# A change to a kernel

A Trainium2 kernel in raw Bass. Each change is traced through the code before it is run; then its result is given, and at the end why.

## The inputs

From the reference program:

~~~python
kernel_name = 'mk_seq_preln_d2_jaxref_r8_7f4aa4'
~~~

The reference program's inputs, by name, type and shape:

~~~text
L0_attn_inputs: float32 [2, 1024, 128]
L0_attn_W_qkv: float32 [128, 4096]
L0_attn_W_out: float32 [2048, 128]
L0_ffn_w_gate: int32 [384, 128]
L0_ffn_w_up: int32 [384, 128]
L0_ffn_w_down: int32 [128, 384]
L1_attn_Wq: float32 [128, 1024]
L1_attn_Wk: float32 [128, 1024]
L1_attn_Wv: float32 [128, 1024]
L1_attn_Wo: float32 [1024, 128]
L1_attn_bo: float32 [128]
L1_ffn_gate_w: float32 [8, 128]
L1_ffn_w1: float32 [8, 128, 128]
L1_ffn_b1: float32 [8, 128]
L1_ffn_w2: float32 [8, 128, 128]
L1_ffn_b2: float32 [8, 128]
~~~

## The kernel

This version passes the check below. Parts that the changes do not touch are left out, as marked.

~~~python
import numpy as np
import concourse.bass as bass
from concourse import mybir
from contextlib import ExitStack
F32 = mybir.dt.float32
F32R = mybir.dt.float32r
I32 = mybir.dt.int32
ALU = mybir.AluOpType
ACT = mybir.ActivationFunctionType
AX = mybir.AxisListType
P = 128
C = 128
BATCH = 2
SEQ = 1024
TOK = BATCH * SEQ
NT = TOK // P
QT = SEQ // P
D = 64
KVH = 16
FH = 384
E = 8
# ... lines 22 to 27 left out
LANES = 4
# ... lines 29 to 31 left out
class Core:
    def __init__(self, nc, ctx):
        self.nc = nc
        def sb(name, shape, dt=F32):
            return ctx.enter_context(nc.sbuf_tensor(name, shape, dt))
        def ps(name, cols):
            return ctx.enter_context(nc.psum_tensor(name, [P, cols], F32))
        self.x = sb("x", [P, NT, C])
# ... lines 40 to 42 left out
        self.S = [self.scores[:, 0:1024], self.scores[:, 1024:2048]]
# ... lines 44 to 47 left out
def wait(eng, sem, value):
    if isinstance(value, int) and value <= 0:
        return
    eng.wait_ge(sem, value)
class Norm:
    def __init__(self, core, ctx):
        nc = core.nc
        self.core = core
        def sb(n, shape, dt=F32):
# ... lines 57 to 64 stand in the diff
        self.xh = sb("xh", [P, TOK], F32R)
        self.xl = sb("xl", [P, TOK], F32R)
        self.last_out = [None, None]
# ... lines 68 to 73 left out
        self.std_ready = sem("std_ready")
        self.scaled = sem("scaled")
        self.xn_ready = sem("xn_ready")
# ... lines 77 to 82 stand in the diff
        if G // 4 % 2 == 0 or G % 4 == 3:
            return self.core.TP[G % 2][:]
        if G % 4 == 0:
            return self.core.S[0][:, 0:512]
# ... lines 87 to 91 left out
    def stats(self, dve, G):
        nc, s = self.core.nc, self.cols(G)
        self.then(dve, nc.vector.reduce_sum(self.sum[:, s], self.core.x[:, s, :], axis=AX.X))
        nc.vector.tensor_scalar(self.neg_mean[:, s], self.sum[:, s], -1.0 / C, None, ALU.mult)\
            .then_inc(self.mean_ready, 1)
    def variance(self, dve, G):
        s = self.cols(G)
        dve.wait_ge(self.squared, G + 1)
        self.core.nc.vector.tensor_scalar(self.var[:, s], self.squares[:, s], 1.0 / C, EPS, ALU.mult, ALU.add)\
            .then_inc(self.var_ready, 1)
    def scale(self, dve, G):
# ... lines 103 to 107 left out
        self.then(dve, nc.vector.tensor_scalar(self.tmp[:, s], self.tmp[:, s], -0.5, 1.5, ALU.mult, ALU.add))
        nc.vector.tensor_tensor(self.rstd[:, s], self.rstd[:, s], self.tmp[:, s], ALU.mult).then_inc(self.scaled, 1)
    def apply(self, eng, G):
        s = self.cols(G)
        eng.wait_ge(self.scaled, G + 1)
        wait(eng, self.turned, G - 2)
# ... lines 114 to 117 left out
    def rest(self, dve, G):
        g = slice(G % 4 * 512, (G % 4 + 1) * 512)
        dve.wait_ge(self.rounded, G + 1)
        self.core.nc.vector.tensor_tensor(self.xl[:, g], self.bank(G), self.xh[:, g].bitcast(F32), ALU.subtract)\
            .then_inc(self.split, 1)
# ... lines 123 to 134 left out
    def round(self, act, G):
# ... lines 136 to 138 left out
        self.core.nc.scalar.activation(out, self.bank(G), ACT.Copy).then_inc(self.rounded, 1)
    def turn(self, pe, G):
        pe.wait_ge(self.xn_ready, G + 1)
        if G == 15:
            pe.wait_ge(self.rounded, G)
        elif G // 4 % 2 == 0:
            wait(pe, self.split, G - 1)
        elif G == 7:
            pe.wait_ge(self.split, G)
        for n in range(LANES):
            last = self.core.nc.tensor.transpose(self.bank(G)[:, n * P:(n + 1) * P], self.xn[G % 3][:, n, :],
                                                 self.core.ident[:])
        last.then_inc(self.turned, 1)
class AttentionMemory:
    def __init__(self, core, ctx):
        def sb(n, shape, dt=F32):
            return ctx.enter_context(core.nc.sbuf_tensor(f"att_{n}", shape, dt))
        self.V = sb("V", [P, NT, KVH * D])
        self.rel = sb("rel", [P, SEQ])
        self.raw = [sb(f"raw{k}", [P, 2, P]) for k in range(2)]
        self.w_hi = [sb(f"w_hi{k}", [P, 2, P], F32R) for k in range(2)]
        self.w_lo = [sb(f"w_lo{k}", [P, 2, P], F32R) for k in range(2)]
        self.w_o = [sb(f"w_o{k}", [P, C]) for k in range(2)]
class Attention:
    def __init__(self, core, ctx, name, memory, norm, group, nq, w_q, w_k, w_out, slopes, ffn):
        nc = core.nc
        self.core, self.nq, self.name = core, nq, name
        self.norm, self.group, self.ffn = norm, group, ffn
        self.xh, self.xl = norm.xh, norm.xl
        self.V, self.rel, self.raw = memory.V, memory.rel, memory.raw
        self.w_hi, self.w_lo, self.w_o = memory.w_hi, memory.w_lo, memory.w_o
        self.w_q, self.w_k, self.w_out, self.slopes = w_q, w_k, w_out, slopes
        self.alibi = slopes is not None
        self.shared = nq == 2
        self.pairs = nq * KVH // 2
        self.units = BATCH * self.pairs
        self.n = self.units * QT
        self.count_projections()
        def sem(n):
            return ctx.enter_context(nc.semaphore(f"{name}_{n}"))
        self.raw_loaded = [sem(f"raw_loaded{k}") for k in range(2)]
# ... lines 180 to 186 stand in the diff
        self.dve_moved = sem("dve_moved")
        self.scored = sem("scored")
# ... lines 189 to 196 stand in the diff
        self.normed = sem("normed")
        self.count_ring()
        norm.last_out[group // 8] = self.ring_fills.index(self.fill["out", self.n // 4 - 1])
    def loop_memory(self, ctx):
        nc, name = self.core.nc, self.name
        def sb(n, shape, dt=F32):
            return ctx.enter_context(nc.sbuf_tensor(f"{name}_{n}", shape, dt))
        self.Qh0, self.Ql0 = ([sb(f"{n}{k}", [P, 512], F32R) for k in range(2)] for n in ("Qh0", "Ql0"))
# ... lines 205 to 210 stand in the diff
        self.recip = sb("recip", [P, 2, 4])
        self.PT = [sb(f"PT{g}", [P, 2, 4 * (g + 1), 512]) for g in range(2)]
        self.o_sb = [sb(f"o_sb{i}", [P, 512]) for i in range(2)]
    def place(self, u):
        if self.shared:
            return u // 4 * 2 + u % 2, u // 2 % 2
# ... lines 217 to 244 stand in the diff
        return self.K1[u % 2 if self.shared else 0]
    def split_of(self, u, m):
        if m % 2 == 0:
# ... lines 248 to 258 stand in the diff
        e = s - LAG - 4
        q, part = e // 4, e % 4
        if not 0 <= q < self.n // 4 or (q % 2 == 0 and part % 2):
            return None, ()
        return q, (range(0, 2), range(2, 3), range(3, 5), range(5, 8))[part] if q % 2 else (part, part + 1)
# ... lines 264 to 271 left out
    def count_ring(self):
        self.fill, self.emptied, self.at, self.before, self.ring_fills = {}, [], [], [], []
        done = {"act": 0, "dve": 0}
        def add(key, engine, spare=None):
            r = self.fill[key] = len(self.emptied)
            done[engine] += 1
            self.emptied.append((engine, done[engine]))
            n = len(self.ring_fills)
            self.at.append(self.core.ring[n % 3][:] if spare is None else spare)
            self.before.append(self.ring_fills[n - 3] if spare is None and n >= 3 else None)
            if spare is None:
                self.ring_fills.append(r)
        for s in self.steps():
            e = s - LAG
            for c in self.chunks(e):
                add(("turn", e, c, 0), "act")
                add(("turn", e, c, 1), "dve", self.spare(s) if c == 1 else None)
            if (q := self.outed(s)) is not None:
                add(("out", q), "dve")
    def spare(self, s):
        return self.core.S[(1, 0, 1)[s % QT]][:, 512:1024] if s % QT < 3 else None
    def bank(self, r):
        return self.at[r]
    def wait_emptied(self, eng, r):
        engine, count = self.emptied[r]
        wait(eng, self.act_moved if engine == "act" else self.dve_moved, count)
    def wait_free(self, pe, r):
        if self.before[r] is not None:
            self.wait_emptied(pe, self.before[r])
    def last_turn(self, e, half):
        return self.fill["turn", e, self.chunks(e)[-1], half]
    def load(self, sp, p):
        raw, loaded = self.raw[p % 2], self.raw_loaded[p % 2]
        sp.dma_start(raw[:, 0, :], self.w_q[:, p * P:(p + 1) * P]).then_inc(loaded, 16)
        if self.shared:
            if p % 2 == 0:
                sp.dma_start(raw[:, 1, :], self.w_k[:, p * D:(p + 2) * D]).then_inc(loaded, 16)
        else:
            for half in range(2):
                sp.dma_start(raw[:, 1, half * D:(half + 1) * D],
                             self.w_k[:, (2 * p + half) * D:(2 * p + half + 1) * D]).then_inc(loaded, 16)
    def load_first(self, sp):
        self.load(sp, 0)
        self.load(sp, 1)
        self.load_out(sp, 0)
        self.load_out(sp, 1)
# ... lines 318 to 335 stand in the diff
                            sp.wait_ge(self.filled, self.fill["out", 2 * self.last_unit(p - 2) + 1] + 1)
                            self.load_out(sp, p)
                    for p in (u // 2 + 2, u // 2 + 3):
                        if p < self.pairs:
# ... lines 340 to 342 left out
        for p in range(2, self.pairs):
            sp.wait_ge(self.w_ready, p - 1)
            self.load(sp, p)
            sp.wait_ge(self.filled, self.fill["out", 2 * self.last_unit(p - 2) + 1] + 1)
            self.load_out(sp, p)
    def pool_weights(self, pool, p):
        nc, k = self.core.nc, p % 2
        keyed = not self.shared or p % 2 == 0
        pool.wait_ge(self.raw_loaded[k], (48 if not self.shared else 32 if keyed else 16) * (p // 2 + 1))
        if self.alibi:
            for h in range(2):
                cols = self.raw[k][:, 0, h * D:(h + 1) * D]
                nc.gpsimd.tensor_scalar(cols, cols, 1.0 / float(self.slopes[2 * p + h]), 0.0, ALU.mult, ALU.add)\
# ... lines 356 to 364 stand in the diff
    def gpsimd(self, pool):
        nc = self.core.nc
        def norm(e):
            nk = (e % QT + 1) * P
            wait(pool, self.recip_done, e + 1)
            for h in range(2):
                p = self.prob[h][e % 4][:, 0:nk]
                nc.gpsimd.tensor_scalar(p, p, self.recip[:, h, e % 4:e % 4 + 1], 0.0, ALU.mult, ALU.add)\
# ... lines 373 to 386 stand in the diff
            nc.gpsimd.iota(self.rel[:], pattern=[[8, SEQ]], base=-8 * (SEQ - P), channel_multiplier=-8,
                           allow_small_or_imprecise_dtypes=True).then_inc(ready, 1)
        else:
            nc.gpsimd.memset(self.rel[:], 0.0).then_inc(ready, 1)
        pool.wait_ge(ready, count + 1)
        nc.gpsimd.affine_select(out=self.rel[:], in_=self.rel[:], compare_op=ALU.is_ge, fill=MASKED,
# ... lines 393 to 410 stand in the diff
            nc.tensor.matmul(out, self.w_hi[k][:, part, :], self.xh[:, tok], start=True, stop=False)
            nc.tensor.matmul(out, self.w_lo[k][:, part, :], self.xh[:, tok], start=False, stop=False)
            nc.tensor.matmul(out, self.w_hi[k][:, part, :], self.xl[:, tok], start=False, stop=True)\
                .then_inc(self.projects, 1)
# ... lines 415 to 433 stand in the diff
                    i = j - lead * h
                    if not 0 <= i < len(products):
                        continue
# ... lines 437 to 444 stand in the diff
                    if i == len(products) - 1:
                        mm.then_inc(self.scored, 1)
        def wait_spare(s):
            u, t = s // QT, s % QT
# ... lines 449 to 455 stand in the diff
            rs = [self.fill["turn", e, c, half] for half in range(2)]
            tiles = range(4 * c, min(4 * c + 4, e % QT + 1))
            for h in range(2):
                wait(pe, self.normed, 2 * e + h + 1)
                for k in tiles:
                    for half in range(2):
                        if h == 0 and k == tiles[0]:
                            self.wait_free(pe, rs[half])
                            if half == 1 and c == 1 and e % QT >= 5:
                                wait_spare(e + LAG)
                        rows, col = slice(half * D, (half + 1) * D), (h * len(tiles) + k - tiles[0]) * D
                        mm = nc.tensor.transpose(self.bank(rs[half])[:, col:col + D],
                                                 self.prob[h][e % 4][rows, k * P:(k + 1) * P], core.ident[rows, rows])
                        if h == 1 and k == tiles[-1]:
                            mm.then_inc(self.filled, 1)
        def values(q, k):
            u, g = q // 2, q % 2
            p, b = self.place(u)
            if k == 0:
                for half in range(2):
                    self.wait_emptied(pe, self.last_turn(4 * q + 3, half))
                wait(pe, self.o_copied, q)
                if q == 0 and self.ffn is not None:
                    wait(pe, self.ffn.copied, 3)
            lo = max(0, k - 4 * g) * P
            for h in range(2):
                j = p if self.nq == 2 else 2 * p + h
                mm = nc.tensor.matmul(core.O[h * D:(h + 1) * D, lo:512], self.V[:, b * QT + k, j * D:(j + 1) * D],
                                      self.PT[g][:, h, k, lo:512], start=(k == 0), stop=(k == 4 * g + 3))
            if k == 4 * g + 3:
                mm.then_inc(self.valued, 1)
        def out(q):
# ... lines 488 to 491 left out
            r = self.fill["out", q]
            self.wait_free(pe, r)
            for k in range(4):
                mm = nc.tensor.matmul(self.bank(r)[:, k * C:(k + 1) * C], self.o_sb[q % 2][:, k * P:(k + 1) * P],
# ... lines 496 to 502 stand in the diff
            if 0 in turns:
                turn(e, 0)
            if s < n:
                scores(s)
# ... lines 507 to 517 stand in the diff
            if self.ffn is not None and 3 <= s <= 5:
                self.ffn.turn(pe, s - 3)
            if s == n + 6:
                self.norm.turn(pe, self.group)
        last = self.ring_fills.index(self.fill["out", n // 4 - 1])
        for g in (1, 2):
            self.wait_emptied(pe, self.ring_fills[last + g - 3])
# ... lines 525 to 535 stand in the diff
            if e >= 4:
                wait(act, self.recip_done, e - 3)
            p = self.prob[h][e % 4]
            nc.scalar.activation(p[:, 0:nk], p[:, 0:nk], ACT.Exp, bias=self.neg_max[:, h, e % 4:e % 4 + 1], scale=-1.0,
                                 accum_out=self.row_sum[:, h, e % 4:e % 4 + 1]).then_inc(self.exped, 1)
        def move(e, c):
            t, r = e % QT, self.fill["turn", e, c, 0]
            nk, q0 = min(4, t + 1 - 4 * c), (t % 4) * P
            wait(act, self.filled, r + 1)
            if t % 4 == 0:
                wait(act, self.valued, e // 4 - 1)
            nc.scalar.activation(self.PT[t // 4][:, :, 4 * c:4 * c + nk, q0:q0 + D],
# ... lines 548 to 554 stand in the diff
                move(s - LAG, 0)
# ... lines 556 to 568 stand in the diff
                if q >= 2:
                    wait(act, self.filled, self.fill["out", q - 2] + 1)
                nc.scalar.activation(self.o_sb[q % 2][:], core.O[:], ACT.Copy).then_inc(self.o_copied, 1)
            if self.ffn is not None and 3 <= s <= 5:
                self.ffn.copy(act, s - 3)
            self.norm_scalar(act, s - n)
    def norm_scalar(self, act, late):
        norm, G = self.norm, self.group
# ... lines 577 to 580 left out
        if late == 2:
            norm.square(act, G + 1, range(2, LANES))
# ... lines 583 to 586 left out
        if late == 6:
            norm.round(act, G)
            if self.ffn is not None:
# ... lines 590 to 601 stand in the diff
            wait(dve, self.scored, 2 * s + h + 1)
            if s >= 4:
                wait(dve, self.filled, self.last_turn(s - 4, 1) + 1)
# ... lines 605 to 607 left out
            nc.vector.tensor_tensor_reduce(
                out=self.prob[h][s % 4][:, 0:nk], in0=core.S[h][:, 0:nk], in1=self.rel[:, SEQ - nk:SEQ],
                scale=-slope / 8, scalar=3e38, op0=ALU.add, op1=ALU.min,
                accum_out=self.neg_max[:, h, s % 4:s % 4 + 1]).then_inc(self.maxed, 1)
        def move(e, c):
            t, r = e % QT, self.fill["turn", e, c, 1]
            nk, q0 = min(4, t + 1 - 4 * c), (t % 4) * P + D
# ... lines 615 to 617 left out
            nc.vector.tensor_copy(self.PT[t // 4][:, :, 4 * c:4 * c + nk, q0:q0 + D],
                                  self.bank(r)[:, 0:2 * nk * D].rearrange("p (h k q) -> p h k q", h=2, q=D))\
                .then_inc(self.dve_moved, 1)
        def recip(e):
            wait(dve, self.exped, 2 * e + 2)
            if e >= 4:
                wait(dve, self.normed, 2 * (e - 4) + 2)
            i = e % 4
            nc.vector.reciprocal(self.recip[:, :, i:i + 1], self.row_sum[:, :, i:i + 1]).then_inc(self.recip_done, 1)
        def add(q):
            u, g = q // 2, q % 2
            r, i = self.fill["out", q], self.place(u)[1] * QT + 4 * g
            wait(dve, self.filled, r + 1)
            if q >= 4:
                wait(dve, self.dve_moved, self.emptied[self.fill["out", q - 4]][1])
# ... lines 633 to 645 stand in the diff
            if s < n:
                most(s, 0)
                most(s, 1)
            if 1 in turns:
# ... lines 650 to 657 stand in the diff
        if late == 0:
            norm.variance(dve, G)
        if late == 2:
            norm.variance(dve, G + 1)
        for g in {-5: (0,), 1: (1,), 2: (2,)}.get(late, ()):
            wait(dve, self.dve_moved, self.emptied[self.fill["out", self.n // 4 - 4 + g]][1])
# ... lines 664 to 671 left out
class FeedForward:
    NF = FH // P
    SCALE = float(np.float32(1.0 / 127.0))
    def __init__(self, core, ctx, w_gate, w_up, w_down):
        nc = core.nc
        self.core = core
        self.sources = [w_gate.rearrange("(n f) c -> f n c", f=P), w_up.rearrange("(n f) c -> f n c", f=P),
                        w_down.rearrange("c (n f) -> c n f", f=P)]
        self.w_T = [ctx.enter_context(nc.sbuf_tensor(f"ffn_w_T{k}", [P, self.NF, P], F32 if k == 2 else F32R))
                    for k in range(3)]
        self.loaded = ctx.enter_context(nc.semaphore("ffn_loaded"))
        self.plain = ctx.enter_context(nc.semaphore("ffn_plain"))
        self.turned = ctx.enter_context(nc.semaphore("ffn_turned"))
        self.copied = ctx.enter_context(nc.semaphore("ffn_copied"))
# ... lines 686 to 697 left out
    def turn(self, pe, k):
# ... lines 699 to 704 left out
    def copy(self, act, k):
        act.wait_ge(self.turned, k + 1)
        self.core.nc.scalar.activation(self.w_T[k][:], self.core.O[:, 0:FH].rearrange("p (n c) -> p n c", c=P),
                                       ACT.Copy).then_inc(self.copied, 1)
class Values:
    def __init__(self, core, ctx, att, w_v):
        nc, name = core.nc, att.name
        self.core, self.att, self.w_v = core, att, w_v
        def sem(n):
            return ctx.enter_context(nc.semaphore(f"{name}_{n}"))
# ... lines 715 to 721 left out
    def split(self, pool):
        nc = self.core.nc
        pool.wait_ge(self.wv_loaded, 16)
        for half in range(2):
            cols = slice(512 * half, 512 * half + 512)
            nc.gpsimd.tensor_copy(self.wvh[:, cols], self.wv[:, cols]).then_inc(self.wv_hi, 1)
            pool.wait_ge(self.wv_hi, half + 1)
            nc.gpsimd.tensor_tensor(self.wvl[:, cols], self.wv[:, cols], self.wvh[:, cols].bitcast(F32), ALU.subtract)\
                .then_inc(self.wv_lo, 1)
    def split_hi(self, act):
        act.wait_ge(self.wv_loaded, 16)
        for half in range(2):
            cols = slice(512 * half, 512 * half + 512)
            self.core.nc.scalar.activation(self.wvh[:, cols], self.wv[:, cols], ACT.Copy).then_inc(self.wv_hi, 1)
    def split_lo(self, dve):
        for half in range(2):
            cols = slice(512 * half, 512 * half + 512)
            dve.wait_ge(self.wv_hi, half + 1)
            self.core.nc.vector.tensor_tensor(self.wvl[:, cols], self.wv[:, cols], self.wvh[:, cols].bitcast(F32),
                                              ALU.subtract).then_inc(self.wv_lo, 1)
    def product(self, pe, t):
        nc, att = self.core.nc, self.att
        if t % LANES == 0:
            pe.wait_ge(att.norm.split, att.group - 4 + t // LANES + 1)
# ... lines 746 to 748 left out
        xh, xl = att.xh[:, t * P:(t + 1) * P], att.xl[:, t * P:(t + 1) * P]
        for half in range(2):
            cols = slice(512 * half, 512 * half + 512)
            if t == 0:
                pe.wait_ge(self.wv_lo, half + 1)
            out = self.core.S[t % 2][:, cols]
# ... lines 755 to 758 left out
    def act_move(self, act, t):
        act.wait_ge(self.done, t + 1)
        self.core.nc.scalar.activation(self.att.V[:, t, 0:512], self.core.S[t % 2][:, 0:512], ACT.Copy)\
            .then_inc(self.by_act, 1)
    def dve_move(self, dve, t):
        dve.wait_ge(self.done, t + 1)
        self.core.nc.vector.tensor_copy(self.att.V[:, t, 512:1024], self.core.S[t % 2][:, 512:1024])\
            .then_inc(self.by_dve, 1)
def busy(core, times):
    for _ in range(times):
        core.nc.tensor.transpose(core.O[:, 0:P], core.ident[:], core.ident[:])
def begin(core, norm, att, x_in, w_v, gate_w, gwT):
    nc = core.nc
    with ExitStack() as ctx:
        val = Values(core, ctx, att, w_v)
        def sem(n):
            return ctx.enter_context(nc.semaphore(f"begin_{n}"))
        x_loaded = [sem(f"x_loaded{g}") for g in range(4)]
# ... lines 777 to 784 stand in the diff
            for g in range(4):
                if g == 2:
# ... lines 787 to 791 left out
            att.load_first(sp)
        @block.gpsimd
        def _(pool):
# ... lines 795 to 797 left out
            nc.gpsimd.affine_select(out=core.ident[:], in_=core.ident[:], compare_op=ALU.not_equal,
                                    fill=1.0, base=0, pattern=[[-1, P]], channel_multiplier=1)\
                .then_inc(const_ready, 1)
            att.distances(pool, const_step, 2)
            norm.apply(pool, 2)
            att.pool_weights(pool, 0)
            norm.apply(pool, 3)
            att.pool_weights(pool, 1)
        @block.vector
        def _(dve):
# ... lines 808 to 841 left out
        def _(act):
# ... lines 843 to 851 left out
            nc.scalar.activation(gwT[:], core.PJ[:, 0:E], ACT.Copy).then_inc(gw_copied, 1)
# ... lines 853 to 870 left out
        def _(pe):
# ... lines 872 to 875 left out
            norm.turn(pe, 0)
            for t in range(NT):
                val.product(pe, t)
                if t in (1, 5, 9):
                    norm.turn(pe, 1 + t // 4)
def loop(core, att):
    nc = core.nc
# ... lines 883 to 888 stand in the diff
        @block.sync
        def _(sp):
            if att.ffn is not None:
                att.ffn.load(sp)
            att.sync(sp)
        @block.gpsimd
        def _(pool):
            att.gpsimd(pool)
        @block.scalar
        def _(act):
            att.scalar(act)
        @block.vector
        def _(dve):
            att.vector(dve)
        @block.tensor
        def _(pe):
            att.tensor(pe)
def middle(core, norm, ffn, att, w_v, bo):
    nc, NF, SCALE = core.nc, ffn.NF, ffn.SCALE
    with ExitStack() as ctx:
        val = Values(core, ctx, att, w_v)
        def sb(n, shape, dt=F32):
            return ctx.enter_context(nc.sbuf_tensor(f"mid_{n}", shape, dt))
        def sem(n):
            return ctx.enter_context(nc.semaphore(f"mid_{n}"))
# ... lines 914 to 921 stand in the diff
        block = ctx.enter_context(nc.Block())
        @block.sync
        def _(sp):
            val.load(sp)
            att.load_first(sp)
            sp.dma_start(bo_wide[:], bo.rearrange("(a c) -> a c", a=1).broadcast_to([P, C])).then_inc(bo_loaded, 16)
        @block.gpsimd
        def _(pool):
            def add_bo(g):
                x = core.x[:, 4 * g:4 * g + 4, :]
                pool.wait_ge(norm.xn_ready, 8 + g + 1)
                nc.gpsimd.tensor_tensor(x, x, bo_wide[:].unsqueeze(1).broadcast_to([P, LANES, C]), ALU.add)
            att.distances(pool, const_step, 0)
            val.split(pool)
# ... lines 936 to 940 left out
            att.pool_weights(pool, 0)
# ... lines 942 to 945 left out
            att.pool_weights(pool, 1)
        @block.tensor
        def _(pe):
            def hide(u):
                c, f = divmod(u, NF)
                if f == 0:
                    pe.wait_ge(norm.split, 4 + c + 1)
# ... lines 953 to 985 left out
        def _(act):
            def gate(u):
# ... lines 988 to 992 left out
            first, second = range(0, 2), range(2, LANES)
# ... lines 994 to 1033 left out
        def _(dve):
# ... lines 1035 to 1042 left out
            def add(c):
                dve.wait_ge(downed, c + 1)
                x = core.x[:, 4 * c:4 * c + 4, :]
                nc.vector.scalar_tensor_tensor(out=x, in0=out_bank[c % 2][:].rearrange("p (n c) -> p n c", c=C),
                                               scalar=SCALE, in1=x, op0=ALU.mult, op1=ALU.add).then_inc(added, 1)
# ... lines 1048 to 1097 left out
def mixture(core, norm, gwT, w1, b1, w2, b2, out):
    nc = core.nc
    out_rows = out.rearrange("(n p) c -> p n c", p=P)
    with ExitStack() as ctx:
        xT = norm.xT
        def sb(n, shape, dt=F32):
            return ctx.enter_context(nc.sbuf_tensor(f"moe_{n}", shape, dt))
# ... lines 1105 to 1108 left out
        stored = ctx.enter_context(nc.semaphore("stored"))
# ... lines 1110 to 1113 left out
        with ExitStack() as c1:
            def sb1(n, shape, dt=F32):
                return c1.enter_context(nc.sbuf_tensor(f"gate_{n}", shape, dt))
# ... lines 1117 to 1124 stand in the diff
            most, count = sb1("most", [P, NT]), sb1("count", [P, E])
            consts, logits_done, shifted, exped = sem("consts"), sem("logits_done"), sem("shifted"), sem("exped")
            counted, summed, dve_done = sem("counted"), sem("summed"), sem("dve_done")
            block = c1.enter_context(nc.Block())
            @block.sync
            def _(sp):
                sp.dma_start(out_rows, core.x[:]).then_inc(stored, 16)
            @block.gpsimd
            def _(pool):
# ... lines 1134 to 1137 left out
            def _(pe):
                def logits(g):
                    pe.wait_ge(norm.rounded, 12 + g + 1)
                    for t in range(g * LANES, (g + 1) * LANES):
                        mm = nc.tensor.matmul(core.S[1][:, t * E:(t + 1) * E], xT[:, t * P:(t + 1) * P],
# ... lines 1143 to 1147 left out
                norm.turn(pe, 15)
# ... lines 1149 to 1153 left out
                nc.tensor.matmul(core.PJ[:, 0:E], ones[:], count[:], start=True, stop=True).then_inc(summed, 1)
            @block.scalar
            def _(act):
# ... lines 1157 to 1164 left out
            def _(dve):
# ... lines 1166 to 1177 left out
                nc.vector.tensor_tensor(left[:], logits, by_row(most[:]), ALU.subtract).then_inc(shifted, 1)
# ... lines 1179 to 1193 left out
                nc.vector.reduce_sum(count[:], chosen[:].rearrange("p n e -> p e n"), AX.X).then_inc(counted, 1)
# ... lines 1195 to 1209 left out
def experts(core, xT, factor, any_kept, w1, b1, w2, b2, out_rows, stored, weigh):
    nc = core.nc
    CH = 4
    with ExitStack() as ctx:
        def sb(n, shape, dt=F32):
            return ctx.enter_context(nc.sbuf_tensor(f"exp_{n}", shape, dt))
        def sem(n):
            return ctx.enter_context(nc.semaphore(f"exp_{n}"))
# ... lines 1218 to 1227 left out
        def _(sp):
# ... lines 1229 to 1245 left out
        def _(pe):
# ... lines 1247 to 1273 left out
        def _(act):
            kept = act.value_load(any_kept[0:1, 0:1], min_val=0, max_val=1)
            with act.If(kept > 0):
                def expert(e):
                    wait(act, turned, e + 1)
                    wait(act, downed, e * CH)
                    for k in range(2):
                        last = nc.scalar.activation(wT[k][:], core.TP[k][:, 0:P], ACT.Copy)
                    last.then_inc(copied, 1)
# ... lines 1283 to 1291 left out
        def _(dve):
            kept = dve.value_load(any_kept[0:1, 0:1], min_val=0, max_val=1)
            with dve.If(kept > 0):
                weigh(dve, weighed)
                def expert(e):
                    for c in range(CH):
                        wait(dve, downed, e * CH + (c + 1))
                        wait(dve, added, e * CH + c)
                        for k in range(4):
                            t = 4 * c + k
                            last = nc.vector.scalar_tensor_tensor(
                                out=core.x[:, t, :], in0=out_bank[c % 2][:, k * P:(k + 1) * P],
                                scalar=factor[:, t, bass.ds(e, 1)], in1=core.x[:, t, :], op0=ALU.mult, op1=ALU.add)
                        last.then_inc(added, 1)
# ... lines 1306 to 1308 left out
def program(nc, inputs, out):
    with ExitStack() as ctx:
        core = Core(nc, ctx)
        a = inputs
        norm = Norm(core, ctx)
        memory = AttentionMemory(core, ctx)
        gwT = ctx.enter_context(nc.sbuf_tensor("gwT", [C, E], F32))
        norm.xT = memory.V[:, 0:2, :].rearrange("p n c -> p (n c)")
# ... lines 1317 to 1319 left out
        att = [Attention(core, ctx, "a0", memory, norm, 4, 2, w0[:, 0:nq0], w0[:, nq0:nq0 + KVH * D],
# ... lines 1321 to 1347 left out
~~~

## The check

Each version is built for the chip and then run in the instruction-level simulator with its race detector on. The run must end, and the outputs must be finite and agree with the reference within bounds. A version can fail by a data race, a semaphore race, a deadlock, NaN or inf, wrong values, a read of memory that it has not written, or a refusal by the build. The simulator fills memory that was never written with NaN and refuses most reads of bytes that still belong to an earlier tile.

## Change 1, to the kernel above

~~~diff
--- before.py
+++ after.py
@@ -57,8 +57,7 @@
             return ctx.enter_context(nc.sbuf_tensor(f"norm_{n}", shape, dt))
         def sem(n):
             return ctx.enter_context(nc.semaphore(f"norm_{n}"))
-        self.xn = [sb(f"xn{k}", [P, LANES, C]) for k in range(3)]
-        self.square_of = None
+        self.xn, self.square_of = None, None
         self.sum, self.neg_mean, self.squares = sb("sum", [P, NT]), sb("neg_mean", [P, NT]), sb("squares", [P, NT])
         self.var, self.std = sb("var", [P, NT]), sb("std", [P, NT])
         self.rstd, self.tmp = sb("rstd", [P, NT]), sb("tmp", [P, NT])
@@ -77,6 +76,12 @@
         self.turned = sem("turned")
         self.rounded = sem("rounded")
         self.split = sem("split")
+    def own_buffers(self, ctx, name):
+        def sb(n):
+            return ctx.enter_context(self.core.nc.sbuf_tensor(f"{name}_{n}", [P, LANES, C], F32))
+        self.xn = [sb(f"xn{k}")[:] for k in range(3)]
+        squares = sb("squares")
+        self.square_of = [squares[:, n, :] for n in range(LANES)]
     def cols(self, G):
         return slice(G % 4 * LANES, (G % 4 + 1) * LANES)
     def bank(self, G):
@@ -180,7 +185,6 @@
         self.w_o_loaded = [sem(f"w_o_loaded{k}") for k in range(2)]
         self.scaled = sem("scaled")
         self.hi_ready = sem("hi_ready")
-        self.swapped = sem("swapped")
         self.w_ready = sem("w_ready")
         self.filled = sem("filled")
         self.act_moved = sem("act_moved")
@@ -189,8 +193,10 @@
         self.maxed = sem("maxed")
         self.exped = sem("exped")
         self.projects = sem("projected")
-        self.split_hi = sem("split_hi")
-        self.split_lo = sem("split_lo")
+        self.taken = sem("taken")
+        self.rounded, self.first_rounded = sem("rounded"), sem("first_rounded")
+        self.keys_split, self.queries_split = sem("keys_split"), sem("queries_split")
+        self.swapped = sem("swapped")
         self.valued = sem("valued")
         self.o_copied = sem("o_copied")
         self.recip_done = sem("recip_done")
@@ -205,6 +211,7 @@
         self.K0 = [sb(f"K0{k}", [P, 2, 512], F32R) for k in range(3 if self.shared else 2)]
         self.K1 = [sb(f"K1{k}", [P, 2, 512], F32R) for k in range(2 if self.shared else 1)]
         self.Qh1, self.Ql1 = (sb(n, [P, 512], F32R) for n in ("Qh1", "Ql1"))
+        self.stage = [sb(f"stage{k}", [P, 512]) for k in range(3)]
         self.prob = [[sb(f"prob{h}{i}", [P, (5 + i) * P]) for i in range(4)] for h in range(2)]
         self.neg_max = sb("neg_max", [P, 2, 4])
         self.row_sum = sb("row_sum", [P, 2, 4])
@@ -217,28 +224,49 @@
         return u // 2, u % 2
     def last_unit(self, p):
         return p // 2 * 4 + 2 + p % 2 if self.shared else 2 * p + 1
-    def keyed(self, u):
-        return not self.shared or u % 2 == 0
-    def slot(self, u, m):
-        return m % 2 if self.keyed(u) else 0
-    def count_projections(self):
-        self.split_index, self.split_before = {}, {}
-        last = {}
-        for u in range(self.units):
-            for m in range(4):
-                if m % 2 == 0 and not self.keyed(u):
-                    continue
-                r = self.split_index[u, m] = len(self.split_index)
-                self.split_before[u, m] = last.get(self.slot(u, m))
-                last[self.slot(u, m)] = r
     def projected(self, s, slot):
-        u, t = (s + 6) // QT, s % QT
+        u, t = s // QT, s % QT
         if t not in (0, 2) or not 0 <= u < self.units:
             return ()
-        return tuple((u, m) for m in ((2, 3) if t == 0 else (0, 1))
-                     if (u, m) in self.split_index and self.slot(u, m) == slot)
+        if not self.shared:
+            pj = (u, 2 + slot) if t == 0 else (u + 1, slot)
+        elif t == 0:
+            pj = ((u, 2) if u % 2 == 0 else (u + 1, 0)) if slot == 0 else None
+        else:
+            pj = (u, 3) if slot == 0 else (u + 1, 1)
+        return (pj,) if pj is not None and pj[0] < self.units else ()
+    def count_projections(self):
+        self.index, self.before_it = {}, {}
+        last = {}
+        def add(pj, slot):
+            self.index[pj] = len(self.index)
+            self.before_it[pj] = last.get(slot)
+            last[slot] = self.index[pj]
+        for slot in range(2):
+            add((0, slot), slot)
+        for s in range(self.n):
+            for slot in range(2):
+                for pj in self.projected(s, slot):
+                    add(pj, slot)
+    def parts(self, u, m):
+        if m % 2 == 0 and self.shared:
+            return ((u, slice(0, D)), (u + 1, slice(D, P)))
+        return ((u, slice(0, P)),)
     def split_count(self, u, m):
-        return self.split_index[u, m]
+        if m % 2:
+            return 2 * u + m // 2 + 1
+        return 4 * (u // 2) + m + u % 2 + 1 if self.shared else 2 * u + m // 2 + 1
+    def stage_of(self, u, m):
+        if self.shared:
+            return self.stage[2 if m % 2 == 0 else (2 * u + m // 2) % 2]
+        return self.stage[self.index[u, m] % 3]
+    def wait_stage(self, act, u, m):
+        r = self.index[u, m]
+        if self.shared:
+            wait(act, *((self.queries_split, self.split_count(u, m) - 2) if m % 2 else
+                        (self.keys_split, self.split_count(u, m) - 1)))
+        else:
+            wait(act, *((self.keys_split, (r - 3) // 2 + 1) if m % 2 else (self.queries_split, (r - 4) // 2 + 1)))
     def keys_of(self, u, half):
         if half == 0:
             return self.K0[u % (3 if self.shared else 2)]
@@ -248,11 +276,6 @@
             k = self.keys_of(u, m // 2)
             return k[:, 0, :], k[:, 1, :]
         return (self.Qh0[u % 2][:], self.Ql0[u % 2][:]) if m == 1 else (self.Qh1[:], self.Ql1[:])
-    def split_parts(self, u, m):
-        if m % 2 == 0 and self.shared:
-            return tuple((rows, *(x[rows] for x in self.split_of(u + j, m)))
-                         for j, rows in enumerate((slice(0, D), slice(D, P))))
-        return ((slice(0, P), *self.split_of(u, m)),)
     def chunks(self, e):
         return range(1 if e % QT < 4 else 2) if 0 <= e < self.n else range(0)
     def values_due(self, s):
@@ -318,18 +341,18 @@
     def load_out(self, sp, p):
         sp.dma_start(self.w_o[p % 2][:], self.w_out[p * P:(p + 1) * P, :]).then_inc(self.w_o_loaded[p % 2], 16)
     def swap(self, sp, u, half):
-        sp.wait_ge(self.split_lo, self.split_count(u, 2 * half) + 1)
-        low, high = slice(0, D), slice(D, P)
-        first, second = (self.keys_of(u + j, half).bitcast(F32) for j in range(2))
-        sp.dma_start(first[high, :, :], first[low, :, :]).then_inc(self.swapped, 16)
-        sp.dma_start(second[low, :, :], second[high, :, :]).then_inc(self.swapped, 16)
-    def swap_count(self, u, half):
-        return 32 * (u // 2 * 2 + half + 1)
+        sp.wait_ge(self.keys_split, self.split_count(u, 2 * half))
+        there, here = slice(0, D), slice(D, P)
+        if u % 2 == 0:
+            there, here = here, there
+        keys = self.keys_of(u, half).bitcast(F32)
+        sp.dma_start(keys[there, :, :], keys[here, :, :]).then_inc(self.swapped, 16)
     def sync(self, sp):
         if self.shared:
             for u in range(0, self.units, 2):
                 for half in range(2):
-                    self.swap(sp, u, half)
+                    for j in range(2):
+                        self.swap(sp, u + j, half)
                 if u % 4 == 0:
                     for p in (u // 2, u // 2 + 1):
                         if p >= 2:
@@ -356,9 +379,9 @@
                     .then_inc(self.scaled, 1)
             pool.wait_ge(self.scaled, 2 * p + 2)
         if p >= 2:
-            pool.wait_ge(self.projects, self.split_count(self.last_unit(p - 2), 3) + 1)
-        parts = slice(0, 2 if keyed else 1)
-        raw, hi, lo = (x[k][:, parts, :] for x in (self.raw, self.w_hi, self.w_lo))
+            pool.wait_ge(self.projects, self.index[self.last_unit(p - 2), 3] + 1)
+        both = slice(0, 2 if keyed else 1)
+        raw, hi, lo = (x[k][:, both, :] for x in (self.raw, self.w_hi, self.w_lo))
         nc.gpsimd.tensor_copy(hi, raw).then_inc(self.hi_ready, 1)
         pool.wait_ge(self.hi_ready, p + 1)
         nc.gpsimd.tensor_tensor(lo, raw, hi.bitcast(F32), ALU.subtract).then_inc(self.w_ready, 1)
@@ -373,14 +396,40 @@
                     .then_inc(self.normed, 1)
         if self.ffn is not None:
             self.ffn.cast(pool)
+        rounded = [0]
+        def split(u, m, part=0):
+            if (u, m) in self.index:
+                rounded[0] += 1
+                self.split(pool, u, m, part, self.rounded, rounded[0])
         for e in range(self.n):
-            u = e // QT
+            u, t = e // QT, e % QT
+            norm(e)
+            if t == 0:
+                split(u, 2)
+            if t == 1:
+                split(u, 3)
+            if t == 2 and not self.shared:
+                split(u + 1, 0)
+            if t == (2 if self.shared else 3):
+                split(u + 1, 1)
+            if self.shared and u % 2 == 1 and t in (0, 3):
+                split(u + 1, 0, t // 3)
+            if self.shared and t == 3:
+                split(u, 2, 1)
             p = u // 4 * 2 + u % 4 if self.shared else u // 2 + 1
-            if e % QT == 2 and (u % 4 >= 2 if self.shared else u % 2 == 0) and 2 <= p < self.pairs:
+            if t == 4 and (u % 4 >= 2 if self.shared else u % 2 == 0) and 2 <= p < self.pairs:
                 self.pool_weights(pool, p)
-            norm(e)
         for g in range(3):
             self.norm.apply(pool, self.group + g)
+    def split(self, eng, u, m, part, sem, count):
+        unit, rows = self.parts(u, m)[part]
+        hi, lo = (x[rows] for x in self.split_of(unit, m))
+        whole = self.stage_of(u, m)[rows, :]
+        eng.wait_ge(self.taken, self.index[u, m] + 1)
+        eng.tensor_copy(hi, whole).then_inc(sem, 1)
+        eng.wait_ge(sem, count)
+        eng.tensor_tensor(lo, whole, hi.bitcast(F32), ALU.subtract)\
+            .then_inc(self.queries_split if m % 2 else self.keys_split, 1)
     def distances(self, pool, ready, count):
         nc = self.core.nc
         if self.alibi:
@@ -393,18 +442,18 @@
                                 base=SEQ - P, pattern=[[-1, SEQ]], channel_multiplier=1).then_inc(ready, 1)
     def tensor(self, pe):
         nc, core, n = self.core.nc, self.core, self.n
-        def project(u, m):
+        def project(u, m, s, slot):
             p, b = self.place(u)
-            k, part, half, slot = p % 2, 1 - m % 2, m // 2, self.slot(u, m)
+            k, part, half = p % 2, 1 - m % 2, m // 2
             tok = slice(b * SEQ + half * 512, b * SEQ + (half + 1) * 512)
             if half == 0:
                 wait(pe, self.w_ready, p + 1)
-            if half == 1 and u > 0:
-                wait(pe, self.maxed, 2 * (QT * u - 1) + slot + 1)
-            elif self.split_before[u, m] is not None:
-                wait(pe, self.split_lo, self.split_before[u, m] + 1)
-            if half == 0 or slot == 1:
-                e = QT * u - 3 if half == 1 else QT * (u - 1) - 2 + slot
+            if s is not None:
+                if s % QT == 0 and s > 0:
+                    wait(pe, self.maxed, 2 * (s - 1) + slot + 1)
+                else:
+                    wait(pe, self.taken, self.before_it[u, m] + 1)
+                e = s - 4 + slot if s % QT == 2 else s - 3 if slot == 1 else -1
                 if e >= 0:
                     self.wait_emptied(pe, self.fill["turn", e, 1, 1])
             out = core.S[slot][:, 512:1024]
@@ -415,19 +464,18 @@
         def scores(s):
             u, t = s // QT, s % QT
             if t % 4 == 0:
-                wait(pe, self.split_lo, self.split_count(u, 1 if t == 0 else 3) + 1)
+                m = t // 2
+                pe.wait_ge(self.queries_split, self.split_count(u, m + 1))
                 if self.shared:
-                    pe.wait_ge(self.swapped, self.swap_count(u, t // 4))
+                    pe.wait_ge(self.swapped, 16 * self.split_count(u, m))
+                else:
+                    pe.wait_ge(self.keys_split, self.split_count(u, m))
             products = []
             for c in self.chunks(s):
                 k0, k1 = c * 512, min((c + 1) * 512, (t + 1) * P)
                 kh, kl = self.split_of(u, 2 * c)
                 qh, ql = (q[:, t % 4 * P:(t % 4 + 1) * P] for q in self.split_of(u, 1 + 2 * (t // 4)))
                 products += [(c, i, q, k, k0, k1) for i, (q, k) in enumerate(((qh, kh), (qh, kl), (ql, kh)))]
-            if t == 4:
-                for slot, e in enumerate((s - 6, s - 5)):
-                    if e % QT >= 5 and e >= 0 and not self.projected(s - 2, slot):
-                        self.wait_emptied(pe, self.fill["turn", e, 1, 1])
             lead = 3 if t >= 5 else 0
             for j in range(len(products) + lead):
                 for h in range(2):
@@ -437,8 +485,12 @@
                     c, part, q, k, k0, k1 = products[i]
                     if part == 0:
                         wait(pe, self.maxed, 2 * (s - 1) + h + 1)
-                        if t == 4 and c == 1 and h == 0 and u + 1 < self.units:
-                            wait(pe, self.split_lo, self.split_count(u + 1, 1) + 1)
+                        if t == 4 and c == 1 and h == 0:
+                            for slot in range(2):
+                                if pj := self.projected(s - 2, slot):
+                                    wait(pe, self.taken, self.index[pj[0]] + 1)
+                                elif u > 0:
+                                    self.wait_emptied(pe, self.fill["turn", s - 6 + slot, 1, 1])
                     rows = slice(h * D, (h + 1) * D)
                     mm = nc.tensor.matmul(core.S[h][:, k0:k1], q[rows, :], k[rows, 0:k1 - k0],
                                           start=(part == 0), stop=(part == 2))
@@ -449,7 +501,7 @@
             if t == 0:
                 wait(pe, self.maxed, 2 * s)
             elif pj := self.projected(u * QT, t - 1):
-                wait(pe, self.split_lo, self.split_count(*pj[0]) + 1)
+                wait(pe, self.taken, self.index[pj[0]] + 1)
             elif t == 2:
                 self.wait_emptied(pe, self.fill["turn", s - 5, 1, 1])
         def turn(e, c):
@@ -496,7 +548,7 @@
                                       self.w_o[p % 2][:], start=True, stop=True)
             mm.then_inc(self.filled, 1)
         for m in range(2):
-            project(0, m)
+            project(0, m, None, m)
         for s in self.steps():
             e = s - LAG
             turns = self.chunks(e)
@@ -507,11 +559,11 @@
             if 1 in turns:
                 turn(e, 1)
             for pj in self.projected(s, 0):
-                project(*pj)
+                project(*pj, s, 0)
             if (q := self.outed(s)) is not None:
                 out(q)
             for pj in self.projected(s, 1):
-                project(*pj)
+                project(*pj, s, 1)
             q, tiles = self.values_due(s)
             for k in tiles:
                 values(q, k)
@@ -525,11 +577,10 @@
             self.norm.turn(pe, self.group + g)
     def scalar(self, act):
         nc, core, n = self.core.nc, self.core, self.n
-        def project(u, m):
-            wait(act, self.projects, self.split_count(u, m) + 1)
-            for rows, hi, lo in self.split_parts(u, m):
-                part = nc.scalar.activation(hi, core.S[self.slot(u, m)][rows, 512:1024], ACT.Copy)
-            part.then_inc(self.split_hi, 1)
+        def take(u, m, slot):
+            wait(act, self.projects, self.index[u, m] + 1)
+            self.wait_stage(act, u, m)
+            nc.scalar.activation(self.stage_of(u, m)[:], core.S[slot][:, 512:1024], ACT.Copy).then_inc(self.taken, 1)
         def exp(e, h):
             nk = (e % QT + 1) * P
             wait(act, self.maxed, 2 * e + h + 1)
@@ -548,7 +599,7 @@
                                  self.bank(r)[:, 0:2 * nk * D].rearrange("p (h k q) -> p h k q", h=2, q=D), ACT.Copy)\
                 .then_inc(self.act_moved, 1)
         for m in range(2):
-            project(0, m)
+            take(0, m, m)
         for s in self.steps():
             turns = self.chunks(s - LAG)
             if 0 in turns:
@@ -556,13 +607,13 @@
             if 0 <= s - 1 < n:
                 exp(s - 1, 1)
             for pj in self.projected(s - 1, 1):
-                project(*pj)
+                take(*pj, 1)
             if 1 in turns:
                 move(s - LAG, 1)
             if s < n:
                 exp(s, 0)
             for pj in self.projected(s, 0):
-                project(*pj)
+                take(*pj, 0)
             q, tiles = self.values_due(s)
             if q is not None and tiles[-1] == 4 * (q % 2) + 3:
                 wait(act, self.valued, q + 1)
@@ -590,12 +641,6 @@
                 self.core.nc.scalar.activation(norm.first_use[:], self.core.ones_row[:, 0:1], ACT.Silu)
     def vector(self, dve):
         nc, core, n = self.core.nc, self.core, self.n
-        def project(u, m):
-            wait(dve, self.split_hi, self.split_count(u, m) + 1)
-            for rows, hi, lo in self.split_parts(u, m):
-                part = nc.vector.tensor_tensor(lo, core.S[self.slot(u, m)][rows, 512:1024], hi.bitcast(F32),
-                                               ALU.subtract)
-            part.then_inc(self.split_lo, 1)
         def most(s, h):
             t, p = s % QT, self.place(s // QT)[0]
             nk = (t + 1) * P
@@ -633,13 +678,12 @@
             x = core.x[:, i:i + 4, :]
             nc.vector.tensor_tensor(x, self.bank(r).rearrange("p (n c) -> p n c", c=C), x, ALU.add)\
                 .then_inc(self.dve_moved, 1)
-        for m in range(2):
-            project(0, m)
+        first = [(m, part) for m in range(2) for part in range(len(self.parts(0, m)))]
+        for count, (m, part) in enumerate(first):
+            self.split(dve, 0, m, part, self.first_rounded, count + 1)
         for s in self.steps():
             if 0 <= s - 2 < n:
                 recip(s - 2)
-            for pj in self.projected(s - 1, 0):
-                project(*pj)
             turns = self.chunks(s - LAG)
             if 0 in turns:
                 move(s - LAG, 0)
@@ -650,8 +694,6 @@
                 move(s - LAG, 1)
             if (q := self.outed(s)) is not None:
                 add(q)
-            for pj in self.projected(s - 1, 1):
-                project(*pj)
             self.norm_vector(dve, s - n)
     def norm_vector(self, dve, late):
         norm, G = self.norm, self.group
@@ -777,8 +819,7 @@
         const_ready, const_step, gw_loaded = sem("const_ready"), sem("const_step"), sem("gw_loaded")
         gw_turned, gw_copied = sem("gw_turned"), sem("gw_copied")
         gw = ctx.enter_context(nc.sbuf_tensor("begin_gw", [E, C], F32))
-        squares = ctx.enter_context(nc.sbuf_tensor("begin_squares", [P, LANES, C], F32))
-        norm.square_of = [squares[:, n, :] for n in range(LANES)]
+        norm.own_buffers(ctx, "begin")
         block = ctx.enter_context(nc.Block())
         @block.sync
         def _(sp):
@@ -883,6 +924,8 @@
     with ExitStack() as ctx:
         att.loop_memory(ctx)
         att.norm.square_of = [att.raw[n // 2][:, n % 2, :] for n in range(LANES)]
+        att.norm.xn = [att.prob[k // 2][3][:, k % 2 * 512:(k % 2 + 1) * 512].rearrange("p (n c) -> p n c", c=C)
+                       for k in range(3)]
         if att.ffn is not None:
             att.ffn.borrow(att.PT[1])
         block = ctx.enter_context(nc.Block())
@@ -914,8 +957,7 @@
         silu = [sb(f"silu{k}", [P, 512]) for k in range(2)]
         h = [sb(f"h{k}", [P, NF, 512]) for k in range(2)]
         bo_wide = sb("bo", [P, C])
-        squares = sb("squares", [P, LANES, C])
-        norm.square_of = [squares[:, n, :] for n in range(LANES)]
+        norm.own_buffers(ctx, "mid")
         gated, upped, silued, hidden = sem("gated"), sem("upped"), sem("silued"), sem("hidden")
         downed, added, bo_loaded, const_step = sem("downed"), sem("added"), sem("bo_loaded"), sem("const_step")
         out_bank = [core.O, core.PJ]
@@ -1117,8 +1159,7 @@
             def sem(n):
                 return c1.enter_context(nc.semaphore(f"gate_{n}"))
             ones = sb1("ones", [P, P])
-            squares = sb1("squares", [P, LANES, C])
-            norm.square_of = [squares[:, n, :] for n in range(LANES)]
+            norm.own_buffers(c1, "gate")
             order = sb1("order", [P, E])
             left, rest, score = (sb1(n, [P, NT, E]) for n in ("left", "rest", "score"))
             first, second = sb1("first", [P, NT, E]), sb1("second", [P, NT, E])
~~~

### Trace

1. Diff, in order.
- Norm: `xn` is no longer three buffers; `own_buffers` makes three `xn` plus a squares buffer per phase.
- Attention semaphores: `split_hi`/`split_lo` give way to `taken`, `rounded`, `first_rounded`, `keys_split`, `queries_split`; `swapped` only moves.
- Loop memory: `stage`, three [P,512] F32 buffers.
- Index maths: `projected`, `count_projections`, `parts`, `split_count`, `stage_of`, `wait_stage`.
- Sync: `swap` issues one DMA per unit.
- Pool: weight wait on `projects`; new splits between norms, weights moved to t == 4.
- PE: `project`, `scores` and `wait_spare` wait on `taken`, the split counters and `swapped`.
- ACT: `take` copies PSUM to `stage`. DVE: projection work removed, except the first splits.
- begin, middle and gate phases: `own_buffers`. Loop: `xn` aliases `prob[0][3]`, `prob[1][3]`.

2. Space. Does the loop grow? `stage` adds 3 x 2 KiB = 6 KiB, and the removed persistent `xn` frees 3 x 4 x 128 x 4 = 6 KiB. Begin, middle and gate each regain 6 KiB as own buffers. Net zero each way.

3. Operand legality. Pool reads `stage`, which is SBUF, never PSUM; this matters because the Trainium skill's PSUM page bars GpSimd from PSUM. `eng.tensor_copy(hi, whole)` has the same rows (0:64, 64:128 or 0:128) on both sides, and the subtraction's two inputs share that start quadrant. ACT alone reads the projections in `core.S[slot][:, 512:1024]`. Legal.

4. Split counts, shared case (`a0` is built with nq 2). `split_count(0,0)` = 1, `(1,0)` = 2, `(0,2)` = 3, `(1,2)` = 4, `(2,0)` = 5, `(3,0)` = 6. DVE first does (0,0) part 0, then part 1, then (0,1): keys_split 1, 2, queries_split 1. Pool at e=0 does (0,2) part 0 -> 3; e=3 part 1 -> 4; e=8 (2,0) part 0 -> 5; e=11 part 1 -> 6. Queries: (0,3) at e=1 -> 2, (1,1) at e=2 -> 3, (1,3) at e=9 -> 4, (2,1) at e=10 -> 5; `2 * u + m // 2 + 1` gives 2, 3, 4, 5. Counts agree. On pool, (1,2) is not in `index`, so `split(u, 2)` at e=8 does nothing.

5. Does DVE-to-pool handover of `keys_split` race? Pool's first key split waits `taken` for (0,2). ACT's `wait_stage` for it needs keys_split >= 2, which both DVE parts give. Its query counterpart (0,3) uses `stage[1]` and waits queries_split >= 0; its `taken` follows PE work after scores(0), which waited for queries_split 1. The two writers are ordered.

6. Deadlock at s=4? PE `scores(4)` needs queries_split 2 and swapped 48. Pool gives queries_split 2 after norm(1), which needs recip(1), issued by DVE at s=3. Key split 3 comes after norm(0). Neither depends on scores(4). For s=12: queries_split 4 at e=9, with recip(9) at s=11. For s=16: queries_split 5 at e=10 and keys_split 5 at e=8. All before their need.

7. WAR on key and query buffers. At e=8 pool writes `K0[2]` for unit 2; at e=11 `K0[0]` for unit 3, whose last reader is unit 0. Norm(11) follows scores(11), so unit 0's products are finished. `Qh1` for unit 1 is rewritten at e=9, after norm(9) implies scored for unit 0's s=7. Closed.

8. Swap direction. For u=0, `there` = high, `here` = low; for u=1 the pair is exchanged. Split part 0 wrote unit 0's low rows and part 1 unit 1's high rows, so the copied halves are the written ones.

9. Swap completion. Which increment meets PE's wait? Sync runs, for u=0 and half=0:
`sp.wait_ge(self.keys_split, self.split_count(u, 2 * half))`, then the DMA with `.then_inc(self.swapped, 16)`, for j=0 and at once for j=1. Their thresholds are 1 and 2. DVE reaches both in its opening splits, with no dependence on PE. PE at s=0 waits `pe.wait_ge(self.swapped, 16 * self.split_count(u, m))` = 16.

10. Could anything order DMA (1,0) after that wait? PE first needs queries_split 1, and DVE issues that split after both key parts. So both swap DMAs may be issued before PE tests 16. There is no sync wait between them on `swapped`. The Trainium skill's DMA page states that completion is not FIFO per issuing engine, and that two DMAs in flight sharing one semaphore let engine increments of the later one fill the earlier's count. Hence 16 can come as partial counts of both, or wholly from unit 1's DMA, while `K0[0]`'s high rows, read by head 1's matmul in scores(0), are not landed.

11. Was this closed before? The removed code waited `32 * (u // 2 * 2 + half + 1)`, = 32 for both initial DMAs. The next pair needed split (0,2), projected after scores(0) on PE, which had already passed 32. So the old total admitted just one set of increments. The new 16 admits two.

12. Other trips. At s=4 the wait is 48; swap (0,1) issues at keys_split 3, swap (1,1) at keys_split 4 from pool e=3. Norm(3) needs scored for e=3, which PE issues before its s=4 wait, and nothing makes pool's part 1 follow that wait. If PE is held by another wait, both may be in flight again. At s=8 the wait is 32, while totals may already include the third and fourth; scores(4)'s wait for 48 does not show the first two complete by a sound argument either. At s=16, 80 has the same pattern. Unit 0 is enough by itself.

13. `xn` alias. Does apply(G=4), slot 1, overwrite `prob[0][3][:, 512:1024]` while PE turns e = n-1? It waits on `scaled`, whose DVE step sits in unprinted lines of `norm_vector`. Those lines decide it; left open. It occurs only at the loop's end, later than s=0.

14. `stage` WAR, non-shared: index 3, `(1,0)` or a query, waits on split counts of the opposite kind through `(r - 3) // 2 + 1` or `(r - 4) // 2 + 1`. For r=3 (odd m) that is keys_split 1, the user of `stage[0]`, index 0. For r=4 (even m) it is queries_split 1, the user of index 1. Matches.

15. Weighing. Counts, capacity, legality and progress close. The swap wait at s=0 is structurally ambiguous on every schedule: two unordered DMA increments can meet one threshold of 16. It comes in the first score of the first loop, ahead of the open `xn` question. The forecast is a semaphore race, with the accompanying data hazard on `K0[0]` as the same fault's second face.

Verdict before the run: it fails with a semaphore race (chance of passing: 17 in 100).

### Result

The version failed with a semaphore race.

~~~text
SemaphoreRace: PE (I-8939) waits for semaphore $133 a0_swapped >= 16, which can be met by SP (I-524) (incremented it to 16) and also by SP (I-526) (incremented it to 32): on hardware the wait may pass after either.
~~~

## Trying a fix

Steps 9 and 10 hold. The threshold 16 on `a0_swapped` is PE's wait in scores(0), and the SP instructions I-524 and I-526 are unit 0's and unit 1's DMAs. A repair must order each swap's increments after the preceding swap's; `swap` does that for every later pair too.

~~~diff
--- before.py
+++ after.py
@@ -343,4 +343,5 @@
     def swap(self, sp, u, half):
         sp.wait_ge(self.keys_split, self.split_count(u, 2 * half))
+        wait(sp, self.swapped, 16 * (self.split_count(u, 2 * half) - 1))
         there, here = slice(0, D), slice(D, P)
         if u % 2 == 0:
~~~

Swaps are issued in `split_count` order 1, 2, 3, 4, 5, so waiting for 16 times the count less one admits one swap at a time. Every increment that PE's threshold leaves out then follows those it counts, at 16, 48, 32 and 64 alike. No cycle arises, because SP waits only for its own issued DMA. No space or semaphore is added. The remaining risk is a fault hidden behind this one, chiefly the `xn` alias over `prob`. Chance of passing: 76 in 100.

The patched version failed with a data race.

~~~text
RaceCondition: Serialization hazard (Pool instruction with Q7 core 4 reading SBUF partitions 64-79 then Pool instruction with Q7 core 0 reading SBUF partitions 64-79): the earlier instruction is Pool instruction #43 and engine Pool is only synchronized with Pool instructions through #40 when the current instruction issues; two Q7 cores both reading, or both writing, the same 16 SBUF partitions at the same time can corrupt data and hang the Pool engine (seen on trn2 hardware). Make the Pool engine wait for the earlier instruction's completion before it issues the current one.
Earlier instruction:
[cut]
~~~

### A second try, on top of the first

The semaphore race on `a0_swapped` is gone; another fault that it hid now shows. `split(u, 2, 1)` first runs at e=3 over rows 64:128, so core 0 takes partitions 64-79, which core 4 serves in a full-tile instruction. `split(u + 1, 1)` at e=2 waits for its copy, consistent with #40; its subtraction and the two products of `norm(3)` follow as #41 to #43. The next copy issues with no wait on them. Change 1's Pool splits on the upper rows set this off. The reverse transition is also open: the upper `lo` subtraction is followed unwaited by `norm(e + 1)`. A repair that leaves these splits on Pool needs a wait or an explicit drain of Pool on both sides of every upper part. The local `split` holds all of them, including `split(u + 1, 0, t // 3)`, and leaves DVE alone. The message's tail is cut.

~~~diff
--- before.py
+++ after.py
@@ -402,5 +402,9 @@
             if (u, m) in self.index:
                 rounded[0] += 1
+                if part:
+                    pool.wait_ge(self.normed, 2 * e + 2)
                 self.split(pool, u, m, part, self.rounded, rounded[0])
+                if part:
+                    pool.wait_ge(self.keys_split, self.split_count(self.parts(u, m)[part][0], m))
         for e in range(self.n):
             u, t = e // QT, e % QT
~~~

Before each upper part the last Pool instruction is head 1's in `norm(e)`, so `normed` at 2e + 2 covers all earlier ones. Afterwards `keys_split` reaches 4 for unit 1 and 6 for unit 3, just the count of that subtraction. Both waits rest only on work already issued, so no deadlock arises. Lower parts start at partition 0 and match the full tiles' cores. The `xn` alias at the loop's end remains the main hidden risk. Chance of passing: 72 in 100.

The patched version passed the check.

The run confirms that neither reported fault remains; it was not run on a chip. The first patch was never passed alone. The `normed` and `keys_split` waits cure the core overlap at both transitions, giving up Pool running ahead there. The `swapped` wait cures the race but also stops a pair's two DMAs from overlapping. The pass does not show which lines order the `xn` alias. The first try's "must order each swap's increments after the preceding swap's" is too strict: an uncounted increment that is ordered after PE's wait is safe too. Its "Steps 9 and 10 hold" is true of their conclusion, but one detail of each is false, as shown below.

## Why change 1 failed

A count shared by several DMAs proves one of them only if no uncounted DMA can add to it before the counted ones are done. Before the change `swap_count(0, 0)` gave the whole pair, and the next pair needed a projection that PE issues after `scores(0)`.

The second rule is that consecutive Pool instructions are no barrier between Q7 cores, and the cores are counted from the operand's start partition. Before the change ACT and DVE made the half-height splits, so the printed Pool code of the loop had no operand that starts at partition 64.

A chip would be exposed to the first fault: the Trainium skill's DMA page says early engine increments of a later DMA can fill an earlier one's count, and reports stale partitions. PE could then read unlanded high rows of `K0[0]`. The core overlap is real on trn2 as well.

The trace in hindsight. The forecast was right; steps 9 and 10 decided it.

Step 9, "with no dependence on PE": each of DVE's opening splits waits for `taken`, which ACT raises after a projection by PE. PE issues those projections before `scores(0)`, so both thresholds can still be reached before its wait there.

Step 10, "wholly from unit 1's DMA": both copies have 64 outer partitions, so k = 16 on the same engines, and the strongly ordered increments allow only a mixed count, which suffices.

Step 12, "nothing makes pool's part 1 follow that wait": `norm(3)` needs `recip(3)`, which DVE issues at s=5 after `most(4, 1)` waits `scored` 10. At most three DMAs then exist, so 48 proves all three, and s=8's 32 is covered. The next exposed wait is 64 at s=12.

Step 14, "index 3, `(1,0)` or a query": index 3 is (0,3); (1,0) is 4.

Step 3 checked only whether each Pool operand is legal. It did not ask whether a half-height Pool split may overlap a full-height Pool instruction, which the second run reported.

Step 13 rested on left-out lines. The patched version keeps that alias and passes.

To carry over. When several DMAs share a semaphore, check for each wait which DMAs can already be issued, and whether each one that the threshold leaves out is ordered after the wait or after the completion of those it counts. When partial-height work moves to Pool, check also which Q7 core serves each partition in the neighbouring Pool instructions.
